# A change to a kernel

A Trainium2 kernel in Tile. Each change is traced through the code before it is run; then its result is given, and at the end why.

## The inputs

From the reference program:

~~~python
kernel_name = 'mk_adaln_d1_jaxref_r4_a8c630'
_drawn_inputs = setup_inputs
def setup_inputs(seed: int=0):
    np.random.seed(seed)
    _w = jnp.asarray
    def _L0_attn_setup():
        import jax, jax.numpy as jnp
        import numpy as np
        B, S, DIM = (2, 512, 256)
        H, DH = (16, 64)
        WIN = 128
        key = jax.random.key(seed)
        k1, k2, k3 = jax.random.split(key, 3)
        x = jax.random.normal(k1, (B, S, DIM), dtype=jnp.float32)
        Wqkv = jax.random.normal(k2, (DIM, 3 * H * DH), dtype=jnp.float32) * DIM ** (-0.5)
        Wout = jax.random.normal(k3, (H * DH, DIM), dtype=jnp.float32) * (H * DH) ** (-0.5)
        return {'x': x, 'Wqkv': Wqkv, 'Wout': Wout}
    _L0_attn_in = _L0_attn_setup()
    def _L0_ffn_setup():
        import math
        import jax, jax.numpy as jnp
        import numpy as np
        B, L, D, FF, E, K = (4, 512, 256, 1024, 8, 2)
        CAPACITY_FACTOR = 1.25
        T = B * L
        CAP = math.ceil(CAPACITY_FACTOR * T * K / E)
        key = jax.random.key(seed)
        ks = jax.random.split(key, 7)
        return {'h': jax.random.normal(ks[0], (B, L, D), dtype=jnp.float32), 'gate_w': 0.02 * jax.random.normal(ks[1], (E, D), dtype=jnp.float32), 'gate_b': jnp.zeros((E,), dtype=jnp.float32), 'W1': 0.02 * jax.random.normal(ks[2], (E, D, FF), dtype=jnp.float32), 'b1': jnp.zeros((E, FF), dtype=jnp.float32), 'W2': 0.02 * jax.random.normal(ks[3], (E, FF, D), dtype=jnp.float32), 'b2': jnp.zeros((E, D), dtype=jnp.float32)}
    _L0_ffn_in = _L0_ffn_setup()
    _L0_c = _w((lambda *s: np.random.randn(*s).astype(np.float32) * 0.05)(2, 256))
    _L0_wmod = _w((lambda *s: np.random.randn(*s).astype(np.float32) * 0.05)(256, 6 * 256) * 256 ** (-0.5))
    _d = {'L0_attn_x': _L0_attn_in['x'], 'L0_attn_Wqkv': _L0_attn_in['Wqkv'], 'L0_attn_Wout': _L0_attn_in['Wout'], 'L0_ffn_gate_w': _L0_ffn_in['gate_w'], 'L0_ffn_gate_b': _L0_ffn_in['gate_b'], 'L0_ffn_W1': _L0_ffn_in['W1'], 'L0_ffn_b1': _L0_ffn_in['b1'], 'L0_ffn_W2': _L0_ffn_in['W2'], 'L0_ffn_b2': _L0_ffn_in['b2'], 'L0_c': _L0_c, 'L0_wmod': _L0_wmod}
    _x0 = _d['L0_attn_x']
    _d['L0_attn_x'] = jax.random.normal(jax.random.fold_in(jax.random.key(seed), 1), (2, 2048, 256), dtype=_x0.dtype)
    del _x0
    return _d
def setup_inputs(seed=0):
    import zlib
    import numpy as np
    out = dict(_drawn_inputs(seed))
    spreads = {'L0_ffn_gate_b': (0.0, 0.8), 'L0_ffn_b1': (0.0, 0.8), 'L0_ffn_b2': (0.0, 0.8)}
    factors = {'L0_ffn_gate_w': 5.811, 'L0_ffn_W1': 7.522, 'L0_ffn_W2': 6.024}
    for name, (base, spread) in spreads.items():
        noise = np.random.default_rng([zlib.crc32(name.encode()), seed]).standard_normal(out[name].shape)
        drawn = base * np.exp(spread * noise) if base else spread * noise
        out[name] = jnp.asarray(drawn.astype(out[name].dtype))
    for name, factor in factors.items():
        out[name] = (out[name] * factor).astype(out[name].dtype)
    return out
~~~

## The kernel

This version passes the check below. Parts that the changes do not touch are left out, as marked.

~~~python
from contextlib import ExitStack
import concourse.bass as bass
import concourse.tile as tile
from concourse import mybir
from concourse._compat import with_exitstack
from concourse.masks import make_identity
FP = mybir.dt.float32
FR = mybir.dt.float32r
I32 = mybir.dt.int32
AF = mybir.ActivationFunctionType
ALU = mybir.AluOpType
AX = mybir.AxisListType
PSUM = bass.MemoryType.PSUM
DRAM = bass.MemoryType.DRAM
P = 128
EPS = 1e-5
MASKED = -1e30
LOG_TINY = -87.33654
BIG = 3.0e38
@with_exitstack
def adaln_block_kernel(
    ctx: ExitStack,
# ... lines 23 to 35 left out
):
    nc = tc.nc
    B, S, D = x.shape
    DH = 64
    H = wqkv.shape[1] // 3 // DH
    HD = H * DH
    E, _, FF = w1.shape
    CAP = 640
    KC = 2
    BUF = KC * CAP
    NSLOT = E * BUF
    T = B * S
    NT = T // P
    ND = D // P
    NP = H // 2
    NF = FF // P
    NB = BUF // P
    SBT = 2
    NG = NT // SBT
    GPB = S // P // SBT
    TS = SBT * P
    EARLY = 4 * P
    WIDE = 6
    QSCALE = DH ** -0.5
    ROW = D + 2 + B * E
    TOK = D
    WGT = D + 2
    xf = x.rearrange("b s d -> (b s) d")
    of = out.rearrange("b s d -> (b s) d")
    dram = ctx.enter_context(tc.tile_pool(name="dram", bufs=1, space=DRAM))
    xbuf = dram.tile([NSLOT, ROW], FP, name="xbuf", tag="xbuf")
    const = ctx.enter_context(tc.tile_pool(name="const", bufs=1))
    bigw = ctx.enter_context(tc.tile_pool(name="bigw", bufs=1))
    stage = ctx.enter_context(tc.tile_pool(name="stage", bufs=2))
    ring = {}
    def bank(name, shape=(P, 512)):
        return ring["pool"].tile(list(shape), FP, tag="ring", name=name, bufs=ring["bufs"])
    ident = const.tile([P, P], FP, name="ident")
    gbr = const.tile([P, B, D], FP, name="gbr")
    rowd = dram.tile([B, 4, D], FP, name="rowd", tag="rowd")
    b1T = const.tile([P, E * NF], FP, name="b1T")
    tri = const.tile([P, P], FP, name="tri")
    ones = const.tile([P, P], FP, name="ones")
    gwT = const.tile([P, ND, E], FP, name="gwT")
    gbias = const.tile([P, E], FP, name="gbias")
    rev = const.tile([P, E], FP, name="rev")
    pref = const.tile([P, NT + 1, KC, E], FP, name="pref")
    tokid = const.tile([P, NT], I32, name="tokid")
    shift = const.tile([P, 2], FP, name="shift")
    fill = const.tile([P, E], I32, name="fill")
    eps = const.tile([P, SBT], FP, name="eps")
    mhalf = const.tile([P, SBT], FP, name="mhalf")
    xp = ctx.enter_context(tc.tile_pool(name="xp", bufs=3))
    cl = ctx.enter_context(tc.tile_pool(name="close", bufs=2))
    small = ctx.enter_context(tc.tile_pool(name="small", bufs=3))
    rows = {}
    def load_rows(b):
        rows["at"] = cl.tile([P, 3, D], FP, tag="rows", name=f"rows_{b}", bufs=1)
        nc.sync.dma_start(
            out=rows["at"].rearrange("p i d -> p (i d)"),
            in_=rowd[b : b + 1, 0:3, :].rearrange("a i d -> a (i d)").to_broadcast([P, 3 * D]),
        )
    def split(hi, lo, raw, scale=None, eng=nc.vector, keep=False):
        if scale is None:
            parts = [nc.scalar.copy(hi, raw), eng.tensor_tensor(lo, raw, hi, ALU.subtract)]
            for p in parts if keep else ():
                tc.keep_in_program_order(p)
        else:
            nc.scalar.mul(hi, raw, scale)
            nc.vector.scalar_tensor_tensor(lo, raw, scale, hi, ALU.mult, ALU.subtract)
    def load(src, shape, name, pool=stage):
        raw = pool.tile(shape, FP, tag="raw", name=f"raw_{name}", bufs=2)
        nc.sync.dma_start(out=raw, in_=src)
        return raw
    def load_split(hi, lo, src, shape, name, scale=None, pool=stage, eng=nc.vector):
        split(hi, lo, load(src, shape, name, pool), scale, eng)
    class Expert:
        def __init__(self, e):
            self.e, self.w, self.raws, self.pieces = e, None, {}, self.steps()
        def parts(self):
            if self.w is None:
                tag = ("big", "odd")[self.e % 2]
                self.w = bigw.tile(
                    [P, 2, ND * FF + NF * D], FR, tag=tag, name=f"we_{self.e}", bufs=1
                )
            return (
                self.w[:, :, 0 : ND * FF].rearrange("p a (k f) -> p a k f", k=ND),
                self.w[:, :, ND * FF :].rearrange("p a (k d) -> p a k d", k=NF),
            )
        def get(self, i):
            e, s = self.e, slice(i % 2 * FF // 2, (i % 2 + 1) * FF // 2)
            if i < 2:
                src, shape = w1[e, :, s].rearrange("(k p) f -> p k f", p=P), [P, ND, FF // 2]
            else:
                src, shape = w2[e, s, :].rearrange("(k p) d -> p k d", p=P), [P, NF // 2, D]
            self.raws[i] = load(src, shape, f"w_{e}_{i}")
        def use(self, i):
            wa, wb = self.parts()
            if i < 2:
                s = slice(i * FF // 2, (i + 1) * FF // 2)
                hi, lo = wa[:, 0, :, s], wa[:, 1, :, s]
            else:
                s = slice((i - 2) * NF // 2, (i - 1) * NF // 2)
                hi, lo = wb[:, 0, s, :], wb[:, 1, s, :]
            split(hi, lo, self.raws.pop(i), keep=self.e > 1)
        def steps(self):
            ahead = 2 if self.e < 2 else 0
            for i in range(ahead):
                self.get(i)
            if ahead:
                yield
            for i in range(4):
                if not ahead:
                    self.get(i)
                self.use(i)
                if ahead and i + ahead < 4:
                    self.get(i + ahead)
                yield
    attn = ExitStack()
    aw = attn.enter_context(tc.tile_pool(name="attn_w", bufs=1))
    wq = bigw.tile([P, 2, ND, 3 * HD], FR, tag="big", name="wq")
    wo = aw.tile([P, 2, NP, D], FR, name="wo")
    after = aw.tile([P, P], FP, name="after")
    within = aw.tile([P, P], I32, name="within")
    kr = bigw.tile([P, 2, NP, 2 * SBT, P], FR, tag="odd", name="kr")
    cols = aw.tile([P, 2, ND, B], FP, name="cols")
    def load_x(g):
        xg = xp.tile([P, SBT, D], FP, tag="x", name=f"x_{g}")
        nc.sync.dma_start(
            out=xg, in_=xf[g * TS : (g + 1) * TS, :].rearrange("(t p) d -> p t d", p=P)
        )
        return xg
    wk = attn.enter_context(tc.tile_pool(name="work", bufs=2, reuse_waits="tile"))
    psa = attn.enter_context(tc.tile_pool(name="psa", bufs=2, space=PSUM, reuse_waits="tile"))
    ring.update(pool=psa, bufs=6)
    def norm_stats(src, name):
        mv = small.tile([P, SBT, 2], FP, tag="mv", name=f"mv_{name}")
        for t in range(SBT):
            st = small.tile([P, 6], FP, tag="st", name=f"st_{name}_{t}")
            nc.vector.bn_stats(st, src[:, t, :])
            nc.vector.bn_aggr(mv[:, t, :], st)
        ve = small.tile([P, SBT], FP, tag="ve", name=f"ve_{name}")
        nc.gpsimd.tensor_tensor(ve, mv[:, :, 1], eps, ALU.add)
        rs = small.tile([P, SBT], FP, tag="rs", name=f"rs_{name}")
        nc.gpsimd.tensor_tensor(rs, ve, mhalf, ALU.pow)
        return mv, rs
    def passes(out_, pairs, start=True, stop=True, **kw):
        last = len(pairs) - 1
        for n, ((ah, al), (bh, bl)) in enumerate(pairs):
            for i, (a, b) in enumerate(((ah, bh), (ah, bl), (al, bh))):
                nc.tensor.matmul(
                    out=out_, lhsT=a, rhs=b,
                    start=start and n == 0 and i == 0,
                    stop=stop and n == last and i == 2, **kw,
                )
    qs, vs, xs, hs = {}, {}, {}, {}
    def norm(g):
        b = g // GPB
        xg = xs[g]
        mv, rs = norm_stats(xg, f"a{g}")
        yield
        z = wk.tile([P, SBT, D], FP, tag="t2", name=f"z_{g}")
        for t in range(SBT):
            nc.vector.tensor_scalar(
                z[:, t, :], xg[:, t, :], mv[:, t, 0:1], rs[:, t : t + 1],
                ALU.subtract, ALU.mult,
            )
        yield
        tp = bank(f"tp_h{g}")
        for k in range(ND):
            for t in range(SBT):
                nc.tensor.transpose(
                    tp[:, k * TS + t * P : k * TS + (t + 1) * P], z[:, t, k * P : (k + 1) * P], ident
                )
        hT = wk.tile([P, ND, TS], FP, tag="t2", name=f"hT_{g}")
        for k in range(ND):
            nc.vector.tensor_scalar(
                hT[:, k, :], tp[:, k * TS : (k + 1) * TS],
                cols[:, 1, k, b : b + 1], cols[:, 0, k, b : b + 1], ALU.mult, ALU.add,
            )
        yield
        hh = wk.tile([P, ND, TS], FR, tag="hh", name=f"hh_{g}")
        hl = wk.tile([P, ND, TS], FR, tag="hl", name=f"hl_{g}")
        nc.scalar.copy(hh, hT)
        yield
        nc.vector.tensor_tensor(hl, hT, hh, ALU.subtract)
        hs[g] = (hh, hl)
        yield
    def project_qk(g, p2, i):
        hh, hl = hs[g]
        slot = (g % 2) * SBT
        pq = bank(f"pq_{g}_{p2}_{i}")
        for j in range(2):
            f = slice(i * HD + (2 * p2 + j) * P, i * HD + (2 * p2 + j + 1) * P)
            passes(
                pq[:, j * TS : (j + 1) * TS],
                [
                    ((wq[:, 0, k, f], wq[:, 1, k, f]), (hh[:, k, :], hl[:, k, :]))
                    for k in range(ND)
                ],
            )
        if i == 0:
            qh = wk.tile([P, 2, TS], FR, tag="qh", name=f"qh_{g}_{p2}", bufs=3)
            ql = wk.tile([P, 2, TS], FR, tag="ql", name=f"ql_{g}_{p2}", bufs=3)
            qs[g, p2] = (qh, ql)
            src, dh, dl = pq.rearrange("p (j t) -> p j t", j=2), qh, ql
        else:
            src = pq.rearrange("p (j t n) -> p j t n", j=2, t=SBT)
            dh, dl = (kr[:, n, 2 * p2 : 2 * p2 + 2, slot : slot + SBT, :] for n in range(2))
        return dh, dl, src
    def part(dh, dl, src):
        nc.scalar.copy(dh, src)
        nc.vector.tensor_tensor(dl, src, dh, ALU.subtract)
    def project_v(g, t, hf):
        hh, hl = hs[g]
        pv = bank(f"pv_{g}_{t}_{hf}")
        f = slice(2 * HD + hf * 512, 2 * HD + (hf + 1) * 512)
        passes(
            pv,
            [
                (
                    (hh[:, k, t * P : (t + 1) * P], hl[:, k, t * P : (t + 1) * P]),
                    (wq[:, 0, k, f], wq[:, 1, k, f]),
                )
                for k in range(ND)
            ],
        )
        v = wl.tile([P, 512], FP, tag=f"v{t}{hf}", name=f"v_{g}_{t}_{hf}", bufs=1 + (t or hf))
        nc.scalar.copy(v, pv)
        vs[g, t, hf] = v
    first = norm(0)
    with tc.tile_pool(name="setup", bufs=1) as sp:
        cr = sp.tile([B * ND, P], FP, name="cr")
        nc.sync.dma_start(out=cr, in_=c.rearrange("b (k p) -> (b k) p", p=P))
        xs[0] = load_x(0)
        wm = sp.tile([P, ND, 6 * D], FP, name="wm")
        wmv = wmod.rearrange("(k p) f -> p k f", p=P)
        nc.sync.dma_start(out=wm[:, :, 0 : 2 * D], in_=wmv[:, :, 0 : 2 * D])
        gw = sp.tile([E, D], FP, name="gw")
        nc.scalar.dma_start(out=gw, in_=gate_w)
        b1r = sp.tile([E * NF, P], FP, name="b1r")
        nc.scalar.dma_start(out=b1r, in_=b1.rearrange("e (k p) -> (e k) p", p=P))
        nc.scalar.dma_start(
            out=gbias, in_=gate_b.rearrange("(a e) -> a e", a=1).to_broadcast([P, E])
        )
        make_identity(nc, ident)
        nc.gpsimd.memset(ones, 1.0)
        nc.gpsimd.affine_select(
            out=tri, in_=ones, pattern=[[1, P]], compare_op=ALU.is_gt, fill=0.0,
            base=0, channel_multiplier=-1,
        )
        zero = sp.tile([P, P], FP, name="zero")
        nc.gpsimd.memset(zero, 0.0)
        nc.gpsimd.affine_select(
            out=after, in_=zero, pattern=[[-1, P]],
            compare_op=ALU.is_ge, fill=MASKED, base=0, channel_multiplier=1,
        )
        wf = sp.tile([P, P], FP, name="wf")
        nc.gpsimd.affine_select(
            out=wf, in_=ones, pattern=[[1, P]], compare_op=ALU.is_gt, fill=0.0,
            base=0, channel_multiplier=-1,
        )
        nc.vector.tensor_copy(within, wf)
        irev = sp.tile([P, E], I32, name="irev")
        nc.gpsimd.iota(irev, pattern=[[-P, E]], base=E * P, channel_multiplier=0)
        nc.vector.tensor_copy(rev, irev)
        nc.gpsimd.iota(tokid, pattern=[[P, NT]], base=0, channel_multiplier=1)
        nc.vector.memset(pref[:, 0, :, :], 0.0)
        nc.vector.memset(eps, EPS)
        nc.vector.memset(mhalf, -0.5)
        next(first)
        sg = sp.tile([B * ND, P], FP, name="sg")
        nc.scalar.activation(sg, cr, AF.Exp, scale=-1.0)
        nc.vector.tensor_scalar(sg, sg, 1.0, None, ALU.add)
        nc.vector.reciprocal(sg, sg)
        nc.vector.tensor_tensor(sg, sg, cr, ALU.mult)
        tp = bank("tp_c")
        nc.tensor.transpose(tp[:, 0 : B * ND], sg, ident[0 : B * ND, 0 : B * ND])
        scT = sp.tile([P, B, ND], FP, name="scT")
        nc.vector.tensor_copy(scT.rearrange("p b k -> p (b k)"), tp[:, 0 : B * ND])
        mc = bank("mod_cols")
        for m in range(2):
            for d in range(ND):
                o = (m * ND + d) * B
                for k in range(ND):
                    nc.tensor.matmul(
                        out=mc[:, o : o + B],
                        lhsT=wm[:, k, m * D + d * P : m * D + (d + 1) * P],
                        rhs=scT[:, :, k],
                        start=(k == 0),
                        stop=(k == ND - 1),
                    )
        colf = cols.rearrange("p m d b -> p (m d b)")
        nc.vector.tensor_copy(colf[:, 0 : ND * B], mc[:, 0 : ND * B])
        nc.vector.tensor_scalar(
            colf[:, ND * B : 2 * ND * B], mc[:, ND * B : 2 * ND * B], 1.0, None, ALU.add
        )
        for _ in first:
            pass
        for i in range(2):
            for j in range(3):
                f = slice(j * HD + i * HD // 2, j * HD + (i + 1) * HD // 2)
                load_split(
                    wq[:, 0, :, f], wq[:, 1, :, f], wqkv[:, f].rearrange("(k p) f -> p k f", p=P),
                    [P, ND, HD // 2], f"wq{i}_{j}", QSCALE if j == 0 else None,
                    pool=sp if (3 * i + j) % 2 else stage,
                    eng=nc.gpsimd if j == 1 or (i, j) == (0, 2) else nc.vector,
                )
        nc.sync.dma_start(out=wm[:, :, 2 * D :], in_=wmv[:, :, 2 * D :])
        for i in range(2):
            s = slice(i * NP // 2, (i + 1) * NP // 2)
            load_split(
                wo[:, 0, s, :], wo[:, 1, s, :],
                wout[i * HD // 2 : (i + 1) * HD // 2, :].rearrange("(k p) d -> p k d", p=P),
                [P, NP // 2, D], f"wo{i}", pool=stage if i else sp,
                eng=nc.gpsimd if i else nc.vector,
            )
        part(*project_qk(0, 0, 0))
        tp = bank("tp_g")
        for k in range(ND):
            nc.tensor.transpose(
                tp[:, k * E : (k + 1) * E], gw[:, k * P : (k + 1) * P], ident[0:E, 0:E]
            )
        nc.vector.tensor_copy(gwT.rearrange("p k e -> p (k e)"), tp[:, 0 : ND * E])
        tp = bank("tp_b1")
        nc.tensor.transpose(tp[:, 0 : E * NF], b1r, ident[0 : E * NF, 0 : E * NF])
        nc.vector.tensor_copy(b1T, tp[:, 0 : E * NF])
        wide4 = sp.tile([B, 4, D], FP, name="wide4")
        sgn = sp.tile([B, D], FP, name="sgn")
        mag = sp.tile([B, D], FP, name="mag")
        for g in range(2):
            mr = bank(f"mod_rows{g}")
            for k in range(ND):
                nc.tensor.matmul(
                    out=mr[0:B, :],
                    lhsT=scT[:, :, k],
                    rhs=wm[:, k, (2 + 2 * g) * D : (4 + 2 * g) * D],
                    start=(k == 0),
                    stop=(k == ND - 1),
                )
            gate, plain = (mr[0:B, 0:D], mr[0:B, D:]) if g == 0 else (mr[0:B, D:], mr[0:B, 0:D])
            nc.vector.tensor_scalar(sgn, gate, 0.0, 2.0, ALU.is_ge, ALU.mult)
            nc.vector.tensor_scalar(sgn, sgn, -1.0, None, ALU.add)
            nc.vector.tensor_tensor(mag, gate, sgn, ALU.mult)
            nc.vector.scalar_tensor_tensor(
                wide4[:, 3 * g, :], mag, 0.25, sgn, ALU.max, ALU.mult
            )
            if g == 0:
                nc.vector.tensor_copy(wide4[:, 1, :], plain)
            else:
                nc.vector.tensor_scalar(wide4[:, 2, :], plain, 1.0, None, ALU.add)
        nc.sync.dma_start(out=rowd, in_=wide4)
        load_rows(0)
        for b in range(B):
            nc.sync.dma_start(out=gbr[:, b, :], in_=rowd[b, 3:4, :].to_broadcast([P, D]))
        xs[1] = load_x(1)
        blank = stage.tile([P, ROW], FP, tag="raw", name="blank")
        nc.gpsimd.memset(blank, 0.0)
        nc.gpsimd.memset(blank[:, TOK : TOK + 1].bitcast(I32), 2 * T)
    def clear(i):
        for r0 in range(i * BUF, (i + 1) * BUF, CAP):
            nc.scalar.dma_start(
                out=xbuf[r0 : r0 + CAP, :].rearrange("(p n) d -> p n d", p=P),
                in_=blank.rearrange("p (a d) -> p a d", a=1).to_broadcast([P, CAP // P, ROW]),
            )
    wl = attn.enter_context(tc.tile_pool(name="work_late", bufs=2, reuse_waits="tile"))
    early = attn.enter_context(tc.tile_pool(name="early", bufs=1, reuse_waits="tile"))
    def key_blocks(g, t):
        own = (g % 2) * SBT + t
        before = (own - 1) % (2 * SBT)
        if before < own:
            return slice(before, own + 1), 0
        return slice(own, before + 1, before - own), 1
    scs, pms, mxs, dens, pTs, avs = {}, {}, {}, {}, {}, {}
    def scores(g, hp):
        first = g % GPB == 0
        qh, ql = (a[:, hp % 2, :] for a in qs[g, hp // 2])
        sc = [bank(f"sc_{g}_{hp}_{h}", (P, SBT, 2 * P)) for h in range(2)]
        for t in range(SBT):
            blk, bef = key_blocks(g, t)
            lo = P if first and t == 0 else 0
            if lo:
                blk = slice(blk.start, blk.start + 1) if bef else slice(blk.stop - 1, blk.stop)
            for i in range(3):
                for h in range(2):
                    r = slice(h * DH, (h + 1) * DH)
                    q = (qh, qh, ql)[i]
                    nc.tensor.matmul(
                        out=sc[h][:, t, lo:],
                        lhsT=q[r, t * P : (t + 1) * P],
                        rhs=kr[r, (0, 1, 0)[i], hp, blk, :],
# ... lines 427 to 429 left out
    def pack(g, hp):
        sc = scs.pop((g, hp))
        pm = wk.tile([P, 2, SBT, P], FP, tag="pm", name=f"pm_{g}_{hp}", bufs=4)
        first = g % GPB == 0
        for h in range(2):
            blocks = sc[h].rearrange("p t (n k) -> p (t n) k", n=2)
            if first:
                nc.vector.tensor_tensor(pm[:, h, 0, :], blocks[:, 1, :], after, ALU.add)
                ts, own, before = slice(1, 2), slice(3, 4), slice(2, 3)
            elif key_blocks(g, 0)[1]:
                ts, own, before = slice(0, 2), slice(0, 4, 3), slice(1, 3)
            else:
                ts, own, before = slice(0, 2), slice(1, 4, 2), slice(0, 4, 2)
            n = ts.stop - ts.start
            nc.scalar.copy(pm[:, h, ts, :], blocks[:, own, :])
            nc.vector.copy_predicated(
                pm[:, h, ts, :],
# ... lines 447 to 450 left out
    def maximum(g, hp):
        mx = small.tile([P, 2, SBT], FP, tag="mx", name=f"mx_{g}_{hp}")
        nc.vector.tensor_reduce(
            mx.rearrange("p h t -> p (h t)"), pms[g, hp].rearrange("p h t k -> p (h t) k"), AX.X,
            ALU.max, negate=True,
        )
        mxs[g, hp] = mx
    def exps(g, hp, tiles):
        pm, mx = pms[g, hp], mxs[g, hp]
        if (g, hp) not in dens:
            dens[g, hp] = small.tile([P, 2, SBT], FP, tag="den", name=f"den_{g}_{hp}", bufs=4)
        den = dens[g, hp]
        for i in tiles:
            h, t = divmod(i, SBT)
            nc.scalar.activation(
                pm[:, h, t, :], pm[:, h, t, :], AF.Exp, bias=mx[:, h, t : t + 1],
                accum_out=den[:, h, t : t + 1],
            )
    def normalize(g, hp):
        pm, den = pms[g, hp], dens.pop((g, hp))
        rd = small.tile([P, 2, SBT], FP, tag="rd", name=f"rd_{g}_{hp}")
        nc.vector.reciprocal(rd, den)
        pmv = pm.rearrange("p h t k -> p (h t) k")
        nc.gpsimd.tensor_tensor(
            pmv, pmv,
            rd.rearrange("p h (t a) -> p (h t) a", a=1).to_broadcast([P, 2 * SBT, P]),
            ALU.mult,
        )
    tps = {}
    def turn(g, hp):
        pm = pms.pop((g, hp))
        tp = bank(f"tp_{g}_{hp}", (P, 2, SBT, P))
        for h in range(2):
            for t in range(SBT):
                nc.tensor.transpose(tp[:, h, t, :], pm[:, h, t, :], ident)
        tps[g, hp] = tp
    def unpack(g, hp):
        t0 = 1 if g % GPB == 0 else 0
        n = SBT - t0
        pT = wl.tile([P, 2, SBT, 2, P], FP, tag="pT", name=f"pT_{g}_{hp}")
# ... lines 491 to 501 left out
    def values(g, hp):
# ... lines 503 to 510 left out
        for n, (v, lo, hi, q0) in enumerate(parts):
# ... lines 512 to 518 left out
        ah = wl.tile([P, TS], FR, tag="ah", name=f"ah_{nm}")
        al = wl.tile([P, TS], FR, tag="al", name=f"al_{nm}")
# ... lines 521 to 524 left out
    def out_project(g, hp):
        ah, al = avs.pop((g, hp))
        if hp == 0:
            pos[g] = psa.tile([P, SBT, D], FP, tag="po", name=f"po_{g}")
        for t in range(SBT):
            s = slice(t * P, (t + 1) * P)
            passes(
                pos[g][:, t, :],
                [((ah[:, s], al[:, s]), (wo[:, 0, hp, :], wo[:, 1, hp, :]))],
                start=(hp == 0 and t == 0), stop=(hp == NP - 1), skip_group_check=True,
            )
    def close(g):
# ... lines 537 to 541 left out
        def wide2(a):
            return a.rearrange("p (t d) -> p t d", t=1).to_broadcast([P, SBT, D])
        h2 = cl.tile([P, SBT, ROW], FP, tag="h2", name=f"h2_{g}")
# ... lines 545 to 573 left out
        h2T = cl.tile([P, SBT * ND, P], FP, tag="h2T", name=f"h2T_{g}", bufs=1)
# ... lines 575 to 583 left out
        lg = small.tile([P, SBT, E], FP, tag="lg", name=f"lg_{g}")
# ... lines 585 to 588 left out
        def tile3(name):
            return small.tile([P, SBT, E], FP, tag=name, name=f"{name}_{g}", bufs=2)
        def tile2(name, n=SBT):
            return small.tile([P, n], FP, tag=name, name=f"{name}_{g}", bufs=2)
        def wide(a):
            return a.rearrange("p (t a) -> p t a", a=1).to_broadcast([P, SBT, E])
# ... lines 595 to 603 left out
        oh = small.tile([P, SBT, KC, E], FP, tag="oh", name=f"oh_{g}")
        pick = small.tile([P, SBT, KC], FP, tag="pick", name=f"pick_{g}")
# ... lines 606 to 611 left out
            first = tile2("first")
# ... lines 613 to 628 left out
        def totals(j, o):
            nc.tensor.matmul(
                out=cnt[:, o : o + KC * E], lhsT=ones,
                rhs=pref[:, j, :, :].rearrange("p k e -> p (k e)"), start=True, stop=True,
            )
            both = small.tile([P, KC, E], FP, tag="both", name=f"both_{g}_{o}", bufs=2)
            nc.vector.tensor_scalar(
                both.rearrange("p k e -> p (k e)"), cnt[:, o : o + KC * E], float(CAP), None, ALU.min
            )
            total = small.tile([P, E], FP, tag="total", name=f"total_{g}_{o}", bufs=2)
            nc.vector.tensor_tensor(total, both[:, 0, :], both[:, 1, :], ALU.add)
            return total
# ... lines 641 to 653 left out
        counts = small.tile([P, n], FP, tag="counts", name=f"counts_{g}", bufs=2)
# ... lines 655 to 666 left out
        def own(counts, name):
            mine = small.tile([P, SBT, KC, E], FP, tag="mine", name=f"{name}_mine_{g}", bufs=2)
            nc.vector.tensor_tensor(mine, counts, oh, ALU.mult)
            r = tile2(name, SBT * KC)
            nc.vector.tensor_reduce(r, mine.rearrange("p t k e -> p (t k) e"), AX.X, ALU.add)
            return r
        kept = small.tile([P, SBT, KC, E], FP, tag="kept", name=f"kept_{g}", bufs=2)
# ... lines 674 to 696 left out
        sslot = small.tile([P, SBT * KC], I32, tag="sslot", name=f"sslot_{g}")
# ... lines 698 to 717 left out
    LAG = 2
# ... lines 719 to 723 left out
    NI = len(items)
    xts, xTs, hms, yps, b2s = {}, {}, {}, {}, {}
    def narrow(q):
        return q > NI - NB // 2 + 1
    def load_b2(e):
        pool = mp if e else const
        b2s[e] = pool.tile([P, D], FP, tag="b2", name=f"b2_{e}")
        nc.sync.dma_start(out=b2s[e], in_=b2[e : e + 1, :].to_broadcast([P, D]))
    def load_slots(q, more=0):
        e, tiles = items[q]
        hi = items[q + more][1].stop
        m = hi - tiles.start
        if q < 2:
            xt = (cl if q else early).tile([P, m, ROW], FP, tag="xt", name=f"xt_{q}", bufs=1)
        else:
            w = WIDE if m > 4 or not more else 4
            xt = mp.tile([P, w, ROW], FP, tag=f"xt{w}", name=f"xt_{q}", bufs=1 if w == 4 else 2)
        r0 = (E - e) * BUF - hi * P
# ... lines 742 to 747 left out
    def turn_slots(q, n0):
        tiles = items[q][1]
        if n0 == 0:
# ... lines 751 to 753 left out
            xTs[q] = [
                (mp if q else early).tile([P, ND, w * P], FR, tag=f"xT{i}{w}", name=f"xT{i}_{q}")
# ... lines 756 to 771 left out
    def first_layer(q, f):
# ... lines 773 to 776 left out
        W = len(tiles) * P
        pool, w, bufs = (mp, WIDE * P, 1) if q else (early, W, 1)
        per = w // W
        if f % per == 0:
            first_layer.at = [
                pool.tile([P, w], FR, tag=f"hm{i}", name=f"hm{i}_{q}_{f}", bufs=2 + bufs)
# ... lines 783 to 786 left out
        r = pool.tile([P, w], FP, tag="r", name=f"r_{q}_{f}", bufs=1)
        nw = (W + 511) // 512
        for i in range(nw):
            s = slice(i * W // nw, (i + 1) * W // nw)
            if q:
                ph = pm_.tile([P, 512], FP, tag="ph", name=f"ph_{q}_{f}_{i}", bufs=3)
# ... lines 793 to 809 left out
    def second_layer(q, f, only=None):
# ... lines 811 to 814 left out
        if q not in yps:
            if q:
                yps[q] = [
                    pm_.tile([P, 2, D], FP, tag=f"y{i}", name=f"y{i}_{q}")
                    for i in range((len(tiles) + two - 1) // two)
                ]
            else:
                yps[q] = [psa.tile([P, 2, D], FP, tag="po", name="y0")]
        for n in range(len(tiles)):
            if only is not None and n != only:
                continue
            s = slice(n * P, (n + 1) * P)
            passes(
                yps[q][n // two][:, n % two, :],
                [((hh[:, s], hl[:, s]), (wb[:, 0, f, :], wb[:, 1, f, :]))],
                start=(f == 0 and n % two == 0), stop=(f == NF - 1), skip_group_check=True,
            )
    scales = {}
    def scale_of(q, n):
        o = WGT + items[q][0]
        pool = mp if q else early
        gw_ = pool.tile([P, D], FP, tag="gw", name=f"gw_{q}_{n}", bufs=6 if q else 1)
        wt = [xts[q][:, n, o + b * E : o + b * E + 1] for b in range(B)]
        scaled = nc.scalar.mul(gw_, gbr[:, 0, :], wt[0])
        if q not in (0, 1, 5):
            tc.keep_in_program_order(scaled)
        nc.vector.scalar_tensor_tensor(gw_, gbr[:, 1, :], wt[1], gw_, ALU.mult, ALU.add)
        tok = pool.tile([P, 1], I32, tag="tok", name=f"tok_{q}_{n}", bufs=7 if q else 1)
        nc.gpsimd.tensor_copy(tok, xts[q][:, n, TOK : TOK + 1].bitcast(I32))
        return gw_, tok
    given = {}
    ready = []
    def results(q, n0, m):
        e = items[q][0]
        two = 1 if narrow(q) else 2
        if q:
            ys = mp.tile([P, 2, D], FP, tag="ys", name=f"ys_{q}_{n0}", bufs=4)
        else:
            ys = early.tile([P, 2, D], FP, tag="ys", name=f"ys_{q}_{n0}")
        nc.vector.tensor_tensor(
            ys[:, 0:m, :], yps[q][n0 // two][:, 0:m, :],
            b2s[e].rearrange("p (a d) -> p a d", a=1).to_broadcast([P, m, D]), ALU.add,
        )
        ready.extend((q, n0 + i, ys[:, i, :]) for i in range(m))
    def give():
        for q, n, y in ready:
            gw_, tok = scales.pop((q, n)) if q else scale_of(q, n)
            (nc.vector if items[q][0] == E - 1 else nc.gpsimd).tensor_tensor(y, y, gw_, ALU.mult)
            add = nc.gpsimd.indirect_dma_start(
                out=of,
                out_offset=bass.IndirectOffsetOnAxis(
                    ap=tok[:, 0:1], axis=0
                ),
                in_=y,
                in_offset=None,
                bounds_check=T - 1,
                oob_is_err=False,
                compute_op=ALU.add,
            )
            ins = add.ins
            for other in given.get(q, ()):
                tc.declare_no_dep(ins, other, reason="different rows")
            given.setdefault(q, []).append(ins)
        ready.clear()
    NU = NG * NP
    NW = NU // 2
    VALUES = [[(0, 0)], [(1, 0)], [(0, 1)], [(1, 1)]]
    LAST_VALUES = [[(0, 0), (1, 0)], [(0, 1)], [], []]
    NORM = ["0B", "1A", "1H", "2A", "2B"]
    CLOSE = ["0H", "1A", "1B", "2H", "3H", "4A", "4B", "5H", "6A", "6B", "6C"]
    LATE = {
        NG - 3: ["0H", "1A", "1B", "2B", "2H", "3A", "3B", "3H", "3C", "3C", "3C"],
        NG - 2: ["0H", "1A", "1B", "2B", "2H", "2C", "3A", "3B", "3M", "3C", "3C"],
        NG - 1: ["0H"],
    }
    places = {}
    def place(work, w, at):
        for a in at:
            places.setdefault((w + int(a[0]), a[1]), []).append(work)
    for g in range(NG):
        if g:
            place(norm(g), (g - 1) * (NP // 2), NORM)
        last = close(g)
        place(last, g * (NP // 2) + 6, LATE.get(g, CLOSE))
    def layers(q):
        for f in range(NF + LAG):
            if f < NF:
                first_layer(q, f)
            if f >= LAG:
                second_layer(q, f - LAG)
            n = f - 6 if q == 1 else f
            if q and 0 <= n < len(items[q][1]):
                scales[q, n] = scale_of(q, n)
            yield
        for n0 in range(0, len(items[q][1]), 2):
            results(q, n0, 2)
    def first_item():
        load_b2(0)
        load_slots(0)
        yield
        turn_slots(0, 0)
        yield
        yield from layers(0)
    experts = {e: Expert(e) for e in range(2)}
    first = first_item()
    place(experts[0].pieces, NW - 4, "0A 2B 2C 3B 3C".split())
    place(experts[1].pieces, NW - 1, "0B 1B 1C 2M 3A".split())
    place(first, NW - 2, "0A 1H 1S 2B 2H 2V 3B 3H 3V 4A".split())
    def go(w, at):
        for work in places.pop((w, at), ()):
            next(work, None)
    def pair(w):
        return [divmod(u, NP) for u in (2 * w, 2 * w + 1)] if 0 <= w < NW else [None, None]
    def iteration(w):
        g, p2 = divmod(w, NP // 2)
        if p2 == NP // 2 - 1 and g + 2 < NG:
            xs[g + 2] = load_x(g + 2)
        for i in range(2 * w - 2, 2 * w):
            if 0 <= i < E:
                clear(i)
        new, old, turned, done = pair(w), pair(w - 1), pair(w - 2), pair(w - 3)
        ahead = [divmod(i, NP // 2) for i in range(w + 1, NW if w == NW - 3 else w + 2) if i < NW]
        if w == NW - 2:
            ahead = []
        if w == NW - 2:
            project_v(g, 1, 1)
# ... lines 941 to 945 left out
        go(w, "A")
        q = [project_qk(*a, 0) for a in ahead[:1]]
        if old[1]:
            exps(*old[1], [0])
        for a in q:
            part(*a)
        if turned[1]:
            turn(*turned[1])
# ... lines 954 to 959 left out
        go(w, "B")
        k = [project_qk(*a, 1) for a in ahead[:1]]
        if old[1]:
            normalize(*old[1])
        for a in k:
            part(*a)
        for a in ahead[1:]:
            for i in range(2):
                part(*project_qk(*a, i))
        if done[0]:
            out_project(*done[0])
        if w < NW:
            for a in VALUES[p2] if g + 1 < NG else LAST_VALUES[p2]:
                project_v(g, *a)
        go(w, "M")
# ... lines 975 to 990 left out
            exps(*new[0], [0, 1])
        if turned[1]:
            values(*turned[1])
        if new[0]:
            exps(*new[0], [2, 3])
        go(w, "V")
    part(*project_qk(0, 0, 1))
    everything = {mybir.EngineType.PE, mybir.EngineType.Activation, mybir.EngineType.DVE, mybir.EngineType.Pool, mybir.EngineType.SP}
    order = tc.manual_schedule(engines=everything)
    order.__enter__()
    for w in range(NW + 3):
        iteration(w)
    next(last)
    next(first)
    next(last)
    next(first)
    next(first, None)
    give()
    attn.close()
    mp = ctx.enter_context(tc.tile_pool(name="moe", bufs=2, reuse_waits="tile"))
    pm_ = ctx.enter_context(tc.tile_pool(name="pmoe", bufs=1, space=PSUM, reuse_waits="tile"))
    ring.update(pool=pm_, bufs=2)
    load_slots(1)
    load_slots(5)
# ... lines 1015 to 1017 left out
    for f in range(NF + LAG + 1):
        next(second, None)
        next(last, None)
        if f in (6, 8):
            turn_slots(5, f - 6)
# ... lines 1023 to 1025 left out
    for f in range(NF + LAG + 1):
        next(third, None)
        if f == 0:
            give()
        if f == 6:
            turn_slots(2, 0)
    order.__exit__(None, None, None)
    def item(q, steps):
        m = len(items[q][1])
        for f in range(NF + (0 if narrow(q) else LAG)):
            if f < NF:
                first_layer(q, f)
            for step in steps.get(f, ()):
                step()
            if f >= LAG and not narrow(q):
                second_layer(q, f - LAG)
            n = f - 1 if q > 1 else f - 5
# ... lines 1043 to 1054 left out
    def do(f, *a):
        return lambda: f(*a)
    def start_expert(e):
        if e < E and e not in experts:
            experts[e] = Expert(e)
            load_b2(e)
    def piece(e):
        start_expert(e)
        if e < E:
            next(experts[e].pieces, None)
    def fills():
        _, v = nc.values_load_multi_w_load_instructions(
            fill[0:1, 0:E], min_val=0, max_val=BUF
        )
        filled.extend(v)
    def further(q):
        e, tiles = items[q]
        with tc.If(filled[e] > tiles.start * P):
            more = q + 1 < NI and items[q + 1][0] == e
            item(q, {3: [do(turn_slots, q + 1, 0)]} if more else {})
            if more:
                further(q + 1)
# ... lines 1077 to 1098 left out
_INS = [
# ... lines 1100 to 1102 left out
def kernel(**inputs):
# ... lines 1104 to 1108 left out
    for name in _INS:
        a = _np.ascontiguousarray(inputs[name])
        arrays[f"in_{name}_dram"] = a
        args.append(
            nc.dram_tensor(f"in_{name}_dram", a.shape, mybir.dt.from_np(a.dtype), kind="ExternalInput").ap()
        )
    shape = arrays["in_L0_attn_x_dram"].shape
    args.append(nc.dram_tensor("out_0_dram", shape, FP, kind="ExternalOutput").ap())
# ... lines 1117 to 1121 left out
~~~

## The check

Each version is built for the chip and then run in the instruction-level simulator with its race detector on. The run must end, and the outputs must be finite and agree with the reference within bounds. A version can fail by a data race, a semaphore race, a deadlock, NaN or inf, wrong values, a read of memory that it has not written, or a refusal by the build. The simulator fills memory that was never written with NaN and refuses most reads of bytes that still belong to an earlier tile. Tile gives a tile its slot at its first write; tiles of one tag take their slots in the order in which the code first writes them, while other ready work may be reordered; a deadlock over slots is found when the kernel is built.

## Change 1, to the kernel above

~~~diff
--- before.py
+++ after.py
@@ -103,12 +103,10 @@
         else:
             nc.scalar.mul(hi, raw, scale)
             nc.vector.scalar_tensor_tensor(lo, raw, scale, hi, ALU.mult, ALU.subtract)
-    def load(src, shape, name, pool=stage):
-        raw = pool.tile(shape, FP, tag="raw", name=f"raw_{name}", bufs=2)
+    def load(src, shape, name, pool=stage, bufs=2):
+        raw = pool.tile(shape, FP, tag="raw", name=f"raw_{name}", bufs=bufs)
         nc.sync.dma_start(out=raw, in_=src)
         return raw
-    def load_split(hi, lo, src, shape, name, scale=None, pool=stage, eng=nc.vector):
-        split(hi, lo, load(src, shape, name, pool), scale, eng)
     class Expert:
         def __init__(self, e):
             self.e, self.w, self.raws, self.pieces = e, None, {}, self.steps()
@@ -207,6 +205,7 @@
                 nc.tensor.transpose(
                     tp[:, k * TS + t * P : k * TS + (t + 1) * P], z[:, t, k * P : (k + 1) * P], ident
                 )
+        yield
         hT = wk.tile([P, ND, TS], FP, tag="t2", name=f"hT_{g}")
         for k in range(ND):
             nc.vector.tensor_scalar(
@@ -263,6 +262,12 @@
         v = wl.tile([P, 512], FP, tag=f"v{t}{hf}", name=f"v_{g}_{t}_{hf}", bufs=1 + (t or hf))
         nc.scalar.copy(v, pv)
         vs[g, t, hf] = v
+    everything = {
+        mybir.EngineType.PE, mybir.EngineType.Activation, mybir.EngineType.DVE,
+        mybir.EngineType.Pool, mybir.EngineType.SP,
+    }
+    order = tc.manual_schedule(engines=everything)
+    order.__enter__()
     first = norm(0)
     with tc.tile_pool(name="setup", bufs=1) as sp:
         cr = sp.tile([B * ND, P], FP, name="cr")
@@ -271,13 +276,39 @@
         wm = sp.tile([P, ND, 6 * D], FP, name="wm")
         wmv = wmod.rearrange("(k p) f -> p k f", p=P)
         nc.sync.dma_start(out=wm[:, :, 0 : 2 * D], in_=wmv[:, :, 0 : 2 * D])
+        def columns(n):
+            i, j = divmod(n, 3)
+            return slice(j * HD + i * HD // 2, j * HD + (i + 1) * HD // 2)
+        raws = {}
+        def get(n):
+            raws[n] = load(
+                wqkv[:, columns(n)].rearrange("(k p) f -> p k f", p=P), [P, ND, HD // 2],
+                f"wq{n}", sp, 5,
+            )
+        def high(n):
+            if n % 3:
+                nc.scalar.copy(wq[:, 0, :, columns(n)], raws[n])
+            else:
+                nc.scalar.mul(wq[:, 0, :, columns(n)], raws[n], QSCALE)
+        def low(n):
+            hi, lo = (wq[:, m, :, columns(n)] for m in range(2))
+            if n % 3:
+                nc.vector.tensor_tensor(lo, raws[n], hi, ALU.subtract)
+            else:
+                nc.vector.scalar_tensor_tensor(lo, raws[n], QSCALE, hi, ALU.mult, ALU.subtract)
+        for n in range(3):
+            get(n)
         gw = sp.tile([E, D], FP, name="gw")
-        nc.scalar.dma_start(out=gw, in_=gate_w)
+        nc.sync.dma_start(out=gw, in_=gate_w)
         b1r = sp.tile([E * NF, P], FP, name="b1r")
-        nc.scalar.dma_start(out=b1r, in_=b1.rearrange("e (k p) -> (e k) p", p=P))
-        nc.scalar.dma_start(
+        nc.sync.dma_start(out=b1r, in_=b1.rearrange("e (k p) -> (e k) p", p=P))
+        nc.sync.dma_start(
             out=gbias, in_=gate_b.rearrange("(a e) -> a e", a=1).to_broadcast([P, E])
         )
+        nc.sync.dma_start(out=wm[:, :, 2 * D :], in_=wmv[:, :, 2 * D :])
+        xs[1] = load_x(1)
+        for n in range(3, 5):
+            get(n)
         make_identity(nc, ident)
         nc.gpsimd.memset(ones, 1.0)
         nc.gpsimd.affine_select(
@@ -304,15 +335,20 @@
         nc.vector.memset(eps, EPS)
         nc.vector.memset(mhalf, -0.5)
         next(first)
+        blank = stage.tile([P, ROW], FP, tag="raw", name="blank", bufs=2)
+        nc.gpsimd.memset(blank, 0.0)
+        nc.gpsimd.memset(blank[:, TOK : TOK + 1].bitcast(I32), 2 * T)
         sg = sp.tile([B * ND, P], FP, name="sg")
         nc.scalar.activation(sg, cr, AF.Exp, scale=-1.0)
         nc.vector.tensor_scalar(sg, sg, 1.0, None, ALU.add)
         nc.vector.reciprocal(sg, sg)
         nc.vector.tensor_tensor(sg, sg, cr, ALU.mult)
+        next(first)
         tp = bank("tp_c")
         nc.tensor.transpose(tp[:, 0 : B * ND], sg, ident[0 : B * ND, 0 : B * ND])
         scT = sp.tile([P, B, ND], FP, name="scT")
         nc.vector.tensor_copy(scT.rearrange("p b k -> p (b k)"), tp[:, 0 : B * ND])
+        next(first)
         mc = bank("mod_cols")
         for m in range(2):
             for d in range(ND):
@@ -325,32 +361,24 @@
                         start=(k == 0),
                         stop=(k == ND - 1),
                     )
+        high(0)
+        low(0)
         colf = cols.rearrange("p m d b -> p (m d b)")
         nc.vector.tensor_copy(colf[:, 0 : ND * B], mc[:, 0 : ND * B])
         nc.vector.tensor_scalar(
             colf[:, ND * B : 2 * ND * B], mc[:, ND * B : 2 * ND * B], 1.0, None, ALU.add
         )
+        next(first)
+        high(1)
         for _ in first:
             pass
-        for i in range(2):
-            for j in range(3):
-                f = slice(j * HD + i * HD // 2, j * HD + (i + 1) * HD // 2)
-                load_split(
-                    wq[:, 0, :, f], wq[:, 1, :, f], wqkv[:, f].rearrange("(k p) f -> p k f", p=P),
-                    [P, ND, HD // 2], f"wq{i}_{j}", QSCALE if j == 0 else None,
-                    pool=sp if (3 * i + j) % 2 else stage,
-                    eng=nc.gpsimd if j == 1 or (i, j) == (0, 2) else nc.vector,
-                )
-        nc.sync.dma_start(out=wm[:, :, 2 * D :], in_=wmv[:, :, 2 * D :])
-        for i in range(2):
-            s = slice(i * NP // 2, (i + 1) * NP // 2)
-            load_split(
-                wo[:, 0, s, :], wo[:, 1, s, :],
-                wout[i * HD // 2 : (i + 1) * HD // 2, :].rearrange("(k p) d -> p k d", p=P),
-                [P, NP // 2, D], f"wo{i}", pool=stage if i else sp,
-                eng=nc.gpsimd if i else nc.vector,
-            )
+        low(1)
+        high(2)
         part(*project_qk(0, 0, 0))
+        low(2)
+        high(3)
+        part(*project_qk(0, 0, 1))
+        get(5)
         tp = bank("tp_g")
         for k in range(ND):
             nc.tensor.transpose(
@@ -360,6 +388,10 @@
         tp = bank("tp_b1")
         nc.tensor.transpose(tp[:, 0 : E * NF], b1r, ident[0 : E * NF, 0 : E * NF])
         nc.vector.tensor_copy(b1T, tp[:, 0 : E * NF])
+        low(3)
+        high(4)
+        low(4)
+        high(5)
         wide4 = sp.tile([B, 4, D], FP, name="wide4")
         sgn = sp.tile([B, D], FP, name="sgn")
         mag = sp.tile([B, D], FP, name="mag")
@@ -384,20 +416,26 @@
                 nc.vector.tensor_copy(wide4[:, 1, :], plain)
             else:
                 nc.vector.tensor_scalar(wide4[:, 2, :], plain, 1.0, None, ALU.add)
+        low(5)
         nc.sync.dma_start(out=rowd, in_=wide4)
         load_rows(0)
         for b in range(B):
             nc.sync.dma_start(out=gbr[:, b, :], in_=rowd[b, 3:4, :].to_broadcast([P, D]))
-        xs[1] = load_x(1)
-        blank = stage.tile([P, ROW], FP, tag="raw", name="blank")
-        nc.gpsimd.memset(blank, 0.0)
-        nc.gpsimd.memset(blank[:, TOK : TOK + 1].bitcast(I32), 2 * T)
-    def clear(i):
-        for r0 in range(i * BUF, (i + 1) * BUF, CAP):
-            nc.scalar.dma_start(
+    def clear():
+        for r0 in range(0, NSLOT, CAP):
+            nc.sync.dma_start(
                 out=xbuf[r0 : r0 + CAP, :].rearrange("(p n) d -> p n d", p=P),
                 in_=blank.rearrange("p (a d) -> p a d", a=1).to_broadcast([P, CAP // P, ROW]),
             )
+    def load_output():
+        for i in range(2):
+            s = slice(i * NP // 2, (i + 1) * NP // 2)
+            raw = load(
+                wout[i * HD // 2 : (i + 1) * HD // 2, :].rearrange("(k p) d -> p k d", p=P),
+                [P, NP // 2, D], f"wo{i}",
+            )
+            yield
+            split(wo[:, 0, s, :], wo[:, 1, s, :], raw)
     wl = attn.enter_context(tc.tile_pool(name="work_late", bufs=2, reuse_waits="tile"))
     early = attn.enter_context(tc.tile_pool(name="early", bufs=1, reuse_waits="tile"))
     def key_blocks(g, t):
@@ -880,7 +918,7 @@
     NW = NU // 2
     VALUES = [[(0, 0)], [(1, 0)], [(0, 1)], [(1, 1)]]
     LAST_VALUES = [[(0, 0), (1, 0)], [(0, 1)], [], []]
-    NORM = ["0B", "1A", "1H", "2A", "2B"]
+    NORM = ["0B", "1A", "1H", "1H", "2A", "2B"]
     CLOSE = ["0H", "1A", "1B", "2H", "3H", "4A", "4B", "5H", "6A", "6B", "6C"]
     LATE = {
         NG - 3: ["0H", "1A", "1B", "2B", "2H", "3A", "3B", "3H", "3C", "3C", "3C"],
@@ -927,11 +965,8 @@
         return [divmod(u, NP) for u in (2 * w, 2 * w + 1)] if 0 <= w < NW else [None, None]
     def iteration(w):
         g, p2 = divmod(w, NP // 2)
-        if p2 == NP // 2 - 1 and g + 2 < NG:
+        if p2 == NP // 2 - 1 and g and g + 2 < NG:
             xs[g + 2] = load_x(g + 2)
-        for i in range(2 * w - 2, 2 * w):
-            if 0 <= i < E:
-                clear(i)
         new, old, turned, done = pair(w), pair(w - 1), pair(w - 2), pair(w - 3)
         ahead = [divmod(i, NP // 2) for i in range(w + 1, NW if w == NW - 3 else w + 2) if i < NW]
         if w == NW - 2:
@@ -994,10 +1029,11 @@
         if new[0]:
             exps(*new[0], [2, 3])
         go(w, "V")
-    part(*project_qk(0, 0, 1))
-    everything = {mybir.EngineType.PE, mybir.EngineType.Activation, mybir.EngineType.DVE, mybir.EngineType.Pool, mybir.EngineType.SP}
-    order = tc.manual_schedule(engines=everything)
-    order.__enter__()
+    outputs = load_output()
+    next(outputs)
+    xs[2] = load_x(2)
+    clear()
+    place(outputs, 1, ["0A", "0C"])
     for w in range(NW + 3):
         iteration(w)
     next(last)
~~~

### Trace

1. Hunks in order.
- `load` gains `bufs`; `load_split` goes.
- `norm` gains a yield between the transposes into `tp` and `hT`.
- `manual_schedule` over all five engines is entered before setup.
- Setup adds `columns`, `get`, `high` and `low` over tag "raw" of `sp` with 5 buffers. `gw`, `b1r` and `gbias` loads move from the scalar queue to sync. The second part of `wm` and `x_1` load earlier.
- `blank` moves up, in `stage`. `next(first)` calls are spread out.
- `high`/`low` replace the `wq` loop. `project_qk(0, 0, 1)` moves into setup.
- `clear()` makes all its DMAs at once, on sync. `load_output` fills `wo` as a generator.
- `NORM` has six entries. `x_2` loads before the loop, and `iteration` skips g = 0.

2. Do the norm steps match the calls? After the change: stats (1), z (2), transposes (3), `hT` (4), `hh` (5), `hl` with `hs[g]` (6). Setup calls next four times, then `for _ in first` drains 5 and 6. For g ≥ 1, `NORM = ["0B", "1A", "1H", "1H", "2A", "2B"]` has six. `place` appends both "1H" entries to one list consecutively, and `go` pops that list and calls next on each, so 3 and 4 run back to back as before. The count is right.

3. Who writes what step 4 of `norm(0)` reads? `cols[:, 1, ...]` and `cols[:, 0, ...]` come from the two `colf` writes, which stand before the fourth `next(first)`. Step 3 needs `z` (second call, before `tp_c`) and `ident` (`make_identity`, earlier). Step 1 needs `eps`, `mhalf` and `xs[0]`, all earlier. Closed.

4. Are all `wq` columns written before use, with the right scale? `divmod(n, 3)` gives (i, j): n = 0 → 0:512, n = 1 → 1024:1536, n = 2 → 2048:2560, n = 3 → 512:1024, n = 4 → 1536:2048, n = 5 → 2560:3072. That covers 3072 columns. `n % 3 == 0` is exactly j == 0, so QSCALE goes to the queries only.
`project_qk(0,0,0)` reads 0:256, after `high(0)` and `low(0)`. `project_qk(0,0,1)` reads 1024:1280, after `high(1)` and `low(1)`. Both need `hs[0]`, set by the drain before `low(1)`. Iteration 0 calls `project_v(0, 0, 0)`, columns 2048:2560, after `low(2)`. `low(5)` precedes the loop. All halves exist in time.

5. Can the five raw slots block, now that each engine keeps program order? `get(0)` to `get(4)` take slots 0 to 4. `get(5)` needs slot 0, whose readers are `high(0)` on ScalarE and `low(0)` on VectorE, both earlier in the code. What those wait for (`raw_wq0`) was issued earlier on sync. The other sync DMAs ahead of `get(5)` write fresh tiles. No wait points forward.

6. PSUM ring, 6 slots: `tp_c` 0, `tp_h0` 1, `mod_cols` 2, `pq_0_0_0` 3, `pq_0_0_1` 4, `tp_g` 5, `tp_b1` 0, `mod_rows0` 2, `mod_rows1` 1. Slot 0's reader is the `scT` copy, slot 1's the `hT` ops, slot 2's the `colf` ops; each comes before the reuse. Six ring banks plus two "po" banks make 8. The wait for a reader leads backward every time.

7. Does interleaving on engines make a cycle? ScalarE order is Exp, `high(0)`, `high(1)`, `hh`, `high(2)`, q copy, `high(3)`, k copy, `high(4)`, `high(5)`. VectorE order is `sg` ops, `scT`, `low(0)`, `colf`, `hT`, `hl`, `low(1)`, q low, `low(2)`, k low, and so on. Each cross wait, such as `hh` on `hT`, or q low on the q copy, refers to an item earlier in the code, so a valid serial order exists.

8. "t2" has two slots: `z_0`, `hT_0`; `z_1` takes `z_0`'s after the transposes. With g = 0 both are done in setup. No block.

9. Space: is `sp` too large with five raws? Bytes per partition: `cr` 512, `wm` 12288, `gw` 1024, `b1r` 512, `zero` 512, `wf` 512, `irev` 32, `sg` 512, `scT` 32 padded, `wide4` 4096, `sgn` 1024, `mag` 1024, raws 5 × 4096 = 20480: 42560.
`wl` and `early` open after `sp` closes, with the other attention pools the same. `wl`: v 7 × 2048 = 14336, pT 2 × 4096, ah and al 4 × 1024: 26624. `early`, with item 0 of two tiles (`yps[0]` has one [P, 2, D] tile, `results(q, 0, 2)`): xt 2208 padded, xT 4096 taken as hi and lo, hm 6 × 1024, r 1024, ys 2048, gw 1024, tok 32: 16576. The sum is 43200, above 42560 by 640. The layout that passes already needs that much, so setup is not the peak. Lines of `turn_slots` and `first_layer` are left out, and could only change the xT and hm counts. Closed on printed tags.

10. `stage` "raw" has two slots: `blank` 0, `wo0` 1, then `wo1` and the expert raws. The load of `wo1` needs a free slot: that of `blank`, once the 16 clear DMAs have finished reading it, or that of `wo0`, once it is split. Trace: before the loop, `next(outputs)` loads `wo0`; `x_2` loads; `clear()` issues range(0, 10240, 640), 16 DMAs. At w = 1 "A": split `wo0`, then load `wo1`. At w = 1 "C": split `wo1`. By data, the clears wait only for the `blank` memsets in setup. "C" is a place used by other work too ("2C", "3C"); the call lies among left-out lines of `iteration`.
First reader of `wo`: `out_project` through `done = pair(w - 3)`, first at w = 3. Halves hp 0–3 and 4–7 are both ready.

11. Do the clears still cover and precede the scatters? Previously iterations 1 to 4 cleared i = 0..7, two DMAs each, the same 16 ranges. The Trainium skill's DMA page says DMAs through one engine or queue are not ordered and a dependent one must wait for the semaphore; here `xbuf` is a tracked tile, the clears come before `close(0)` at w = 6, and their writes are disjoint. Moving from scalar to sync leaves the tracked order intact; the scatter lines are left out.

12. `x` tag, 3 slots: x_0, x_1, x_2 are loaded with no reuse. `if p2 == NP // 2 - 1 and g and g + 2 < NG` drops only the load at w = 3, which was x_2. At w = 7 x_3 takes x_0's slot, as earlier. `norm(2)` starts at w = 4 with `xs[2]` present.

13. Operands: `nc.scalar.copy`/`mul` into float32r and VectorE subtracts over SBUF are legal for these engines. `gw`, `b1r`, `gbias` are plain or broadcast DMAs, which sync may issue. The second `wm` DMA writes columns 512 and up, while the early matmuls read 0:512; disjoint. `kr` is written by the moved k projection in slots 0:2 before `scores` of iteration 0.

14. Removed names: `load_split` has no printed caller left, and `order`/`everything` are defined before `order.__exit__`.

15. Weighed: every wait followed leads to earlier code, every new read has an earlier writer. The riskiest new access is the `wo1` load, perhaps into the slot of `blank`, closed by the clears being issued before the loop and, by data, depending only on setup. The tight space sum is next. The forecast is that the version passes.

Verdict before the run: it passes the check (chance of passing: 84 in 100).

### Result

The version passed the check. It also gave the right result on a Trainium2 chip.

## Why change 1 passed

A near version read memory that it had not written, or went out of bounds:

~~~text
RuntimeError: Attempt to read data for sbuf tensor cols_99 (id: 25) accessed memory that's uninitialized
~~~

From that version to this one:

~~~diff
--- before.py
+++ after.py
@@ -350,5 +350,4 @@
         nc.vector.tensor_copy(scT.rearrange("p b k -> p (b k)"), tp[:, 0 : B * ND])
         next(first)
-        next(first)
         mc = bank("mod_cols")
         for m in range(2):
@@ -967,5 +966,5 @@
     def iteration(w):
         g, p2 = divmod(w, NP // 2)
-        if p2 == NP // 2 - 1 and g + 2 < NG:
+        if p2 == NP // 2 - 1 and g and g + 2 < NG:
             xs[g + 2] = load_x(g + 2)
         new, old, turned, done = pair(w), pair(w - 1), pair(w - 2), pair(w - 3)
~~~

The easiest place to break was the hand-stepped generator `first = norm(0)`. The new `yield` after the transposes makes it six steps, and its fourth builds `hT_0` from `cols[:, 1, k, b : b + 1]` and `cols[:, 0, k, b : b + 1]`. Only the two `colf` writes fill `cols`.

Setup calls `next(first)` after the `mhalf` memset (stats), before `tp_c` (z), after the `scT` copy (transposes), and after the `colf` writes (`hT`). The position of this last call, below `nc.vector.tensor_scalar(colf[:, ND * B : 2 * ND * B], ...)`, keeps the version right; `for _ in first` then runs the `hh` and `hl` steps.

The near version had a second `next(first)` before `mc = bank("mod_cols")`, so the fourth step came ahead of both `colf` writes. Its message names exactly that tensor: `cols_99` is read while uninitialized. The reading instruction is not named; it is likely the `hT_0` `tensor_scalar`. The deciding rule, that a read needs a writer earlier in the code, comes from the code and the message. The old kernel had no such split: its third step, transposes plus `hT`, ran only in `for _ in first`, after `colf`.

The trace in hindsight. The forecast was right. Step 3 decided it, with step 2's count: four explicit `next(first)` calls, and the fourth stands after both `colf` writes, so `hT_0` reads filled `cols`. Recounted: six yields against six `NORM` entries, 16 clears, 42560 bytes in `sp`. Step 15 names the `wo1` slot as riskiest, while the near version broke where step 3 had looked.

Step 9's 43200 bytes rest on an item-0 size inferred from `yps[0]`. Step 10's call at "C", step 9's tags and step 11's scatters rest on left-out lines. The pass settles, in the checker, the doubts about space, slot waits and the split of `wo`; the chip run gave the right result as well.

To carry over. When a change adds a `yield` to a generator that setup code steps by hand, number every `next` call again and check that each step's inputs, here `cols`, are written above the call that now runs it.
